# A change to a kernel

A Trainium2 kernel in Tile for eight cores. Each change is traced through the code before it is run; then its result is given, and at the end why.

## The reference

~~~python
import numpy as np
import jax
import jax.numpy as jnp
def _softmax(x, axis=-1):
    return jax.nn.softmax(x, axis=axis)
def _gelu(x):
    return jax.nn.gelu(x, approximate=True)
def _silu(x):
    return jax.nn.silu(x)
def _sigmoid(x):
    return jax.nn.sigmoid(x)
def _layernorm(x, axis=-1, eps=1e-05):
    m = jnp.mean(x, axis=axis, keepdims=True)
    v = jnp.var(x, axis=axis, keepdims=True)
    return (x - m) / jnp.sqrt(v + eps)
def _scatter_add(tgt, idx, src, axis=0):
    return tgt.at[idx].add(src)
def _segment_sum(src, seg, n):
    return jax.ops.segment_sum(src, seg, n)
kernel_name = 'mk_flamingo_gated_d1_seqx_r4_717db2'
def setup_float32(seed: int=0):
    np.random.seed(seed)
    _w = jnp.asarray
    def _rec_inputs():
        import jax
        import jax.numpy as jnp
        _rk = jax.random.key(0)
        x = -0.0002928 + 1 * jax.random.normal(jax.random.fold_in(_rk, 1), (4, 1024, 256), jnp.float32)
        _lenS = 1024 - jax.random.randint(jax.random.fold_in(_rk, 7), (4,), 0, max(1, 1024 // 4) + 1, jnp.int32)
        _lenS2 = 64 - jax.random.randint(jax.random.fold_in(_rk, 8), (4,), 0, max(1, 64 // 4) + 1, jnp.int32)
        _ctx_1024P = jax.random.normal(jax.random.fold_in(_rk, 11), (4, 16, 256), jnp.float32)
        _ctx_1024c = jax.random.dirichlet(jax.random.fold_in(_rk, 511), 0.3 * jnp.ones((16,), jnp.float32), (4, 64))
        _ctx_1024t = jnp.einsum('bsk,bkd->bsd', _ctx_1024c, _ctx_1024P)
        _ctx_1024t = _ctx_1024t * jax.lax.rsqrt(jnp.mean(jnp.square(_ctx_1024t)) + 1e-12) * 0.953939
        ctx_1024 = -1.39393e-06 + 0.999914 * (_ctx_1024t + 0.3 * jax.random.normal(jax.random.fold_in(_rk, 611), (4, 64, 256), jnp.float32))
        _g = jax.random.normal(jax.random.fold_in(_rk, 9001), (2, 1), jnp.float32)
        _g = jnp.sign(_g) * jnp.maximum(jnp.abs(_g), 1.0) + (_g == 0) * 1.0
        g_xattn = _g[0]
        g_ffn = _g[1]
        return (x, ctx_1024, g_xattn, g_ffn)
    x, ctx_1024, g_xattn, g_ffn = _rec_inputs()
    def _L0_xattn_setup():
        import jax, jax.numpy as jnp
        import numpy as np
        B, L, D_MODEL = (2, 512, 256)
        N_HEADS, D_K = (16, 64)
        key = jax.random.key(0)
        ks = jax.random.split(key, 8)
        std = float(np.sqrt(2.0 / (D_MODEL + D_K)))
        std_p = float(np.sqrt(1.0 / (N_HEADS * D_K)))
        return {'q': jax.random.normal(ks[0], (B, L, D_MODEL), jnp.float32), 'k': jax.random.normal(ks[1], (B, L, D_MODEL), jnp.float32), 'v': jax.random.normal(ks[2], (B, L, D_MODEL), jnp.float32), 'w_qs': jax.random.normal(ks[3], (N_HEADS, D_MODEL, D_K), jnp.float32) * std, 'w_ks': jax.random.normal(ks[4], (N_HEADS, D_MODEL, D_K), jnp.float32) * std, 'w_vs': jax.random.normal(ks[5], (N_HEADS, D_MODEL, D_K), jnp.float32) * std, 'w_proj': jax.random.normal(ks[6], (D_MODEL, N_HEADS * D_K), jnp.float32) * std_p, 'b_proj': jnp.zeros((D_MODEL,), jnp.float32)}
    _L0_xattn_all = _L0_xattn_setup()
    _L0_xattn_in = {k: v for k, v in _L0_xattn_all.items() if k in ('w_qs', 'w_ks', 'w_vs', 'w_proj', 'b_proj')}
    del _L0_xattn_all
    def _L0_ffn_setup():
        import jax, jax.numpy as jnp
        import numpy as np
        K = 2
        key = jax.random.key(0)
        k1, k2, k3, k4 = jax.random.split(key, 4)
        B, S, D, E, F = (2, 256, 256, 8, 1024)
        x = jax.random.normal(k1, (B, S, D), dtype=jnp.float32)
        gate_w = jax.random.normal(k2, (E, D), dtype=jnp.float32) * (1.0 / np.sqrt(D))
        w1 = jax.random.normal(k3, (E, D, F), dtype=jnp.float32) * (1.0 / np.sqrt(D))
        w2 = jax.random.normal(k4, (E, F, D), dtype=jnp.float32) * (1.0 / np.sqrt(F))
        return {'x': x, 'gate_w': gate_w, 'w1': w1, 'w2': w2}
    _L0_ffn_all = _L0_ffn_setup()
    _L0_ffn_in = {k: v for k, v in _L0_ffn_all.items() if k in ('gate_w', 'w1', 'w2')}
    del _L0_ffn_all
    return {'x': x, 'ctx_1024': ctx_1024, 'g_xattn': g_xattn, 'g_ffn': g_ffn, 'L0_xattn_w_qs': _L0_xattn_in['w_qs'], 'L0_xattn_w_ks': _L0_xattn_in['w_ks'], 'L0_xattn_w_vs': _L0_xattn_in['w_vs'], 'L0_xattn_w_proj': _L0_xattn_in['w_proj'], 'L0_xattn_b_proj': _L0_xattn_in['b_proj'], 'L0_ffn_gate_w': _L0_ffn_in['gate_w'], 'L0_ffn_w1': _L0_ffn_in['w1'], 'L0_ffn_w2': _L0_ffn_in['w2']}
def reference_float32(x, ctx_1024, g_xattn, g_ffn, L0_xattn_w_qs, L0_xattn_w_ks, L0_xattn_w_vs, L0_xattn_w_proj, L0_xattn_b_proj, L0_ffn_gate_w, L0_ffn_w1, L0_ffn_w2):
    import jax
    import jax.numpy as jnp
    def _L0_xattn_ref(q, k, v, w_qs, w_ks, w_vs, w_proj, b_proj):
        import jax, jax.numpy as jnp
        import numpy as np
        B, L, D_MODEL = (2, 512, 256)
        N_HEADS, D_K = (16, 64)
        qh = jnp.einsum('bld,hdk->hblk', q, w_qs)
        kh = jnp.einsum('bld,hdk->hblk', k, w_ks)
        vh = jnp.einsum('bld,hdk->hblk', v, w_vs)
        attn = jax.nn.softmax(jnp.einsum('hblk,hbmk->hblm', qh, kh), axis=-1)
        out = jnp.einsum('hblm,hbmk->hblk', attn, vh) * qh
        out = out.transpose(1, 2, 0, 3).reshape(q.shape[0], q.shape[1], -1)
        return out @ w_proj.T + b_proj
    def _L0_ffn_ref(x, gate_w, w1, w2):
        import jax, jax.numpy as jnp
        import numpy as np
        K = 2
        D = x.shape[-1]
        xt = x.reshape(-1, D)
        T = xt.shape[0]
        E = gate_w.shape[0]
        logits = jnp.einsum('td,ed->te', xt, gate_w)
        w_topk, sel = jax.lax.top_k(logits, K)
        w_topk = jax.nn.softmax(w_topk.astype(jnp.float32), axis=-1).astype(x.dtype)
        combine = jnp.zeros((T, E), dtype=x.dtype)
        combine = combine.at[jnp.arange(T)[:, None], sel].add(w_topk)
        h = jax.nn.silu(jnp.einsum('td,edf->tef', xt, w1))
        y = jnp.einsum('tef,efd->ted', h, w2)
        out = jnp.einsum('ted,te->td', y, combine)
        return out.reshape(x.shape)
    x = x + jnp.tanh(g_xattn[0]) * _L0_xattn_ref(_layernorm(x, axis=-1), ctx_1024, ctx_1024, L0_xattn_w_qs, L0_xattn_w_ks, L0_xattn_w_vs, L0_xattn_w_proj, L0_xattn_b_proj)
    x = x + jnp.tanh(g_ffn[0]) * _L0_ffn_ref(_layernorm(x, axis=-1), L0_ffn_gate_w, L0_ffn_w1, L0_ffn_w2)
    return x
_drawn_inputs = setup_float32
def setup_float32(seed=0):
    import zlib
    import numpy as np
    out = dict(_drawn_inputs(seed))
    spreads = {'L0_xattn_b_proj': (0.0, 0.1)}
    factors = {}
    for name, (base, spread) in spreads.items():
        noise = np.random.default_rng([zlib.crc32(name.encode()), seed]).standard_normal(out[name].shape)
        drawn = base * np.exp(spread * noise) if base else spread * noise
        out[name] = jnp.asarray(drawn.astype(out[name].dtype))
    for name, factor in factors.items():
        out[name] = (out[name] * factor).astype(out[name].dtype)
    return out
def setup_inputs():
    return {k: jnp.asarray(v).astype(jnp.bfloat16) for k, v in setup_float32(0).items()}
def reference(**inputs):
    out = reference_float32(**{k: v.astype(jnp.float32) for k, v in inputs.items()})
    return jax.tree.map(lambda v: v.astype(jnp.bfloat16), out)
~~~

## The kernel

This version passes the check below. Parts that the changes do not touch are left out, as marked.

~~~python
from concourse import bass, mybir
from concourse.libnrt import ArmIdentity
from concourse.replica_groups import get_dma_mask_from_physical
F32 = mybir.dt.float32
F16 = mybir.dt.float16
BF16 = mybir.dt.bfloat16
ACT = mybir.ActivationFunctionType
ALU = mybir.AluOpType
AX = mybir.AxisListType
PS = bass.MemoryType.PSUM
I32 = mybir.dt.int32
U32 = mybir.dt.uint32
NT = 4
CAP = 96
def input_shard_spec():
    return {
        "x": (("core_a", "core_b"), "hbm", None),
        "ctx_1024": (("core_a", "core_b"), None, None),
    }
def kernel(tc, ins, outs):
    nc = tc.nc
    x, ctx = ins["x"], ins["ctx_1024"]
# ... lines 23 to 26 left out
    with (
        tc.tile_pool(name="const", bufs=1) as cp,
        tc.tile_pool(name="act", bufs=1) as ap,
        tc.tile_pool(name="work", bufs=2) as wp_,
        tc.tile_pool(name="moe", bufs=2) as mo,
        tc.tile_pool(name="psum", bufs=1, space=PS, reuse_waits="tile") as ps,
    ):
        at_scope = tc.tile_pool(name="attn", bufs=1)
        at = at_scope.__enter__()
        def bank(shape, dtype, name, tag):
            return ps.tile(shape, dtype, name=name, tag=tag, bufs={"a": 2, "b": 2, "c": 1, "v": 2, "r": 1}[tag])
        def after(inst, earlier):
            tc.add_manual_dep(inst.ins, earlier.ins.name, mybir.DependencyInfo(mybir.DependencyClass.NoSync, mybir.DependencyReason.DATA),
                              reason="issue order")
        nc.scalar.preload_act_table_set("natural_log_exp_and_others")
        xs = cp.tile([128, NT, 256], BF16, name="xs")
# ... lines 43 to 45 left out
        cs = at.tile([64, 256], BF16, name="cs")
        nc.scalar.dma_start(out=cs[:], in_=ctx[:, :, :].rearrange("b m d -> (b m) d"))
        gx = cp.tile([128, 2], BF16, name="gx")
        nc.gpsimd.dma_start(out=gx[:, 0:1], in_=ins["g_xattn"][:].rearrange("(o d) -> o d", o=1).broadcast_to([128, 1]))
        nc.gpsimd.dma_start(out=gx[:, 1:2], in_=ins["g_ffn"][:].rearrange("(o d) -> o d", o=1).broadcast_to([128, 1]))
        wq_s = at.tile([128, 2, 1024], BF16, name="wq_s")
        wk_s = at.tile([128, 2, 1024], BF16, name="wk_s")
# ... lines 53 to 57 left out
        wv_s = at.tile([128, 2, 16, 64], BF16, name="wv_s")
        for c in range(2):
            nc.sync.dma_start(out=wv_s[:, c], in_=wv[:, c * 128:(c + 1) * 128, :].rearrange("h p k -> p h k"))
        wpT = at.tile([128, 8, 256], BF16, name="wpT")
        nc.sync.dma_start(out=wpT[:], in_=wp[:, :], transpose=True)
        w1_s = cp.tile([128, 8, 2, 1024], BF16, name="w1_s")
        w2_s = cp.tile([128, 8, 8, 256], BF16, name="w2_s")
# ... lines 65 to 67 left out
        warm = cp.tile([128, 512], BF16, name="warm")
        nc.vector.memset(warm[:], 0.0)
        idf = cp.tile([128, 128], F16, name="idf")
# ... lines 71 to 73 left out
        idb = cp.tile([128, 128], BF16, name="idb")
        nc.gpsimd.tensor_copy(idb[:], idf[:])
        epst = cp.tile([128, 1], F32, name="epst")
        nc.vector.memset(epst[:], 1e-5)
        kbd = at.tile([128, 8, 128], F16, name="kbd")
        nc.vector.memset(kbd[:], 0.0)
        vbd = at.tile([128, 8, 128], F16, name="vbd")
        nc.vector.memset(vbd[:], 0.0)
        mx = at.tile([128, NT, 128], BF16, name="mx")
        nc.vector.memset(mx[:], 0.0)
        bp_s = at.tile([128, 256], BF16, name="bp_s")
        nc.gpsimd.dma_start(out=bp_s[:], in_=bp[:].rearrange("(o d) -> o d", o=1).broadcast_to([128, 256]))
        gw_s = cp.tile([8, 256], BF16, name="gw_s")
        nc.gpsimd.dma_start(out=gw_s[:], in_=gw[:, :])
        nind = at.tile([128, 8, 2, 64], BF16, name="nind")
# ... lines 89 to 91 left out
        ones_bd = cp.tile([128, 128], F16, name="ones_bd")
# ... lines 93 to 95 left out
        ones_f = cp.tile([128, 128], F16, name="ones_f")
        nc.gpsimd.memset(ones_f[:], 1.0)
        ust = cp.tile([128, 128], F16, name="ust")
        nc.gpsimd.affine_select(out=ust[:], in_=ones_f[:], compare_op=ALU.is_gt, fill=0.0,
                                base=0, pattern=[[1, 128]], channel_multiplier=-1)
        io_i = cp.tile([128, CAP], I32, name="io_i")
        nc.gpsimd.iota(io_i[:], pattern=[[1, CAP]], base=1, channel_multiplier=0)
        io1 = cp.tile([128, CAP], F16, name="io1")
        nc.gpsimd.tensor_copy(io1[:], io_i[:])
        ip_i = cp.tile([128, 1], I32, name="ip_i")
        nc.gpsimd.iota(ip_i[:], pattern=[[0, 1]], base=1, channel_multiplier=1)
        sid = cp.tile([128, 1], F32, name="sid")
        nc.gpsimd.tensor_copy(sid[:], ip_i[:])
        ie_i = cp.tile([128, 2, 2, 8], I32, name="ie_i")
        nc.gpsimd.iota(ie_i[:], pattern=[[0, 2], [0, 2], [1, 8]], base=0, channel_multiplier=0)
        ioe = cp.tile([128, 2, 2, 8], F32, name="ioe")
        nc.gpsimd.tensor_copy(ioe[:], ie_i[:])
        eo_i = cp.tile([128, 2, 8], I32, name="eo_i")
        nc.gpsimd.iota(eo_i[:], pattern=[[0, 2], [CAP, 8]], base=-1, channel_multiplier=0)
        eoff = cp.tile([128, 2, 8], F32, name="eoff")
        nc.gpsimd.tensor_copy(eoff[:], eo_i[:])
        mhalf = cp.tile([128, 2], F32, name="mhalf")
        nc.gpsimd.memset(mhalf[:], -0.5)
        mone = cp.tile([128, 2], F32, name="mone")
        nc.gpsimd.memset(mone[:], -1.0)
        euler = cp.tile([128, 2], F32, name="euler")
        nc.gpsimd.memset(euler[:], 2.718281828459045)
        xn = at.tile([128, NT, 256], F16, name="xn")
        st1 = ap.tile([128, NT, 6], F32, name="st1")
        mv1 = ap.tile([128, NT, 2], F32, name="mv1")
        rs1 = ap.tile([128, NT], F32, name="rs1")
        def act_rstd(mv, rs, g):
            sl = slice(2 * g, 2 * g + 2)
            lv = wp_.tile([128, 2], F32, name="lv")
            nc.scalar.activation(lv[:], mv[:, sl, 1], ACT.Ln, bias=epst[:])
            nc.scalar.activation(rs[:, sl], lv[:], ACT.Exp, scale=-0.5)
# ... lines 132 to 139 left out
        tga = cp.tile([128, 2], F32, name="tga")
# ... lines 141 to 144 left out
        tg = cp.tile([128, 2], F32, name="tg")
        nc.vector.tensor_scalar(tg[:], tga[:], -2.0, 1.0, op0=ALU.mult, op1=ALU.add)
        bg = at.tile([128, 256], F32, name="bg")
        nc.gpsimd.tensor_scalar(bg[:], bp_s[:], tg[:, 0:1], None, op0=ALU.mult)
        xsb = at.tile([128, NT, 256], F32, name="xsb")
        for t in range(NT):
            nc.gpsimd.tensor_tensor(xsb[:, t, :], xs[:, t, :], bg[:], op=ALU.add)
        xnT = at.tile([128, 2, 512], F16, name="xnT")
        ctT = at.tile([128, 2, 128], BF16, name="ctT")
        gT = cp.tile([128, 2, 8], F16, name="gT")
        qT = at.tile([128, 8, 512], F16, name="qT")
        mxT = at.tile([128, 512], BF16, name="mxT")
        ao = at.tile([128, 8, 512], F16, name="ao")
        x1 = ap.tile([128, NT, 256], F16, name="x1")
        xn2 = ap.tile([128, NT, 256], F16, name="xn2")
        st2 = ap.tile([128, NT, 6], F32, name="st2")
        mv2 = ap.tile([128, NT, 2], F32, name="mv2")
        rs2 = ap.tile([128, NT], F32, name="rs2")
        lg = ap.tile([128, NT, 8], F32, name="lg")
        v8 = ap.tile([128, NT, 8], F32, name="v8")
        ix8 = ap.tile([128, NT, 8], U32, name="ix8")
        mk = ap.tile([128, NT, 2, 8], F32, name="mk")
        mskp = ap.tile([128, 2, 3, 8], F16, name="mskp")
        nc.gpsimd.memset(mskp[:], 0.0)
        cw = ap.tile([128, NT, 8], F32, name="cw")
        sidx = ap.tile([128, 2, 2], I32, name="sidx")
        swt = ap.tile([128, 2, 2], F32, name="swt")
        cnt = ap.tile([128, 2, 8], F32, name="cnt")
        rk = ap.tile([128, NT, 8], F32, name="rk")
        def transpose_xn(g):
            px = bank([128, 2, 256], F16, "px", "rv"[g])
            for c in range(2):
                for t in range(2):
                    nc.tensor.transpose(px[:, c, t * 128:(t + 1) * 128], xn[:, 2 * g + t, c * 128:(c + 1) * 128], idf[:])
            (nc.scalar.copy if g else nc.vector.tensor_copy)(xnT[:, :, g * 256:(g + 1) * 256], px[:])
        def keys(hf):
            pk = bank([128, 4, 64], F32, "pk", "c")
            for j in range(4):
                for c in range(2):
                    nc.tensor.matmul(pk[:, j, :], wk_s[:, c, (hf * 4 + j) * 128:(hf * 4 + j + 1) * 128], ctT[:, c, 0:64],
                                     start=(c == 0), stop=(c == 1))
            copy = nc.scalar.copy if hf else nc.vector.tensor_copy
            copy(kbd[0:64, hf * 4:hf * 4 + 4, 0:64], pk[0:64])
            copy(kbd[64:128, hf * 4:hf * 4 + 4, 64:128], pk[64:128])
        def queries(g, j0, eng=None, tag="v"):
            if True:
                pq = bank([128, 2, 256], F32, "pq", tag)
                for j in range(2):
                    for c in range(2):
                        nc.tensor.matmul(pq[:, j, :], wq_s[:, c, (j0 + j) * 128:(j0 + j + 1) * 128],
                                         xnT[:, c, g * 256:(g + 1) * 256], start=(c == 0), stop=(c == 1))
                (eng.tensor_copy if eng else nc.scalar.copy)(qT[:, j0:j0 + 2, g * 256:(g + 1) * 256], pq[:])
        s1s, pms = {}, {}
        def s1_pe(hf, t, tag="a"):
            s1 = s1s[hf, t] = bank([128, 4, 128], F32, "s1", tag)
            for j in range(4):
                nc.tensor.matmul(s1[:, j, :], qT[:, hf * 4 + j, t * 128:(t + 1) * 128], kbd[:, hf * 4 + j, :],
                                 start=True, stop=True)
        def max_dve(hf, t):
            nc.vector.tensor_reduce(mx[:, t, hf * 8:hf * 8 + 8], s1s[hf, t][:].rearrange("p j (h m) -> p (j h) m", h=2),
                                    axis=AX.X, op=ALU.max)
        def mx_pe(g):
            pm = pms[g] = bank([128, 2, 128], BF16, "pm", "a")
            for t in range(2):
                nc.tensor.transpose(pm[:, t, :], mx[:, 2 * g + t, :], idb[:])
        def mx_dve(g):
            nc.vector.tensor_copy(mxT[:, g * 256:(g + 1) * 256], pms[g][:].rearrange("p t m -> p (t m)"))
        exps, avs, lns, rcs, qss = {}, {}, {}, {}, {}
        def s2_pe(g, j0):
            tk = slice(g * 256, (g + 1) * 256)
            s2 = exps[g, j0] = bank([128, 2, 256], F32, "s2", "b")
            for j in range(2):
                nc.tensor.matmul(s2[:, j, :], kbd[:, j0 + j, :], qT[:, j0 + j, tk], start=(j == 0), stop=False,
                                 skip_group_check=True)
        def s2_max_pe(g, j0):
            for j in range(2):
                nc.tensor.matmul(exps[g, j0][:, j, :], nind[:, j0 + j].rearrange("p a m -> p (a m)"),
                                 mxT[:, g * 256:(g + 1) * 256], start=False, stop=True, skip_group_check=True)
        def exp_act(g, j0):
            pT = wp_.tile([128, 2, 256], F16, name="pT", bufs=5)
            nc.scalar.activation(pT[:], exps[g, j0][:], ACT.Exp)
            exps[g, j0] = pT
        def sm_pe(g, j0, tag="c"):
            pT = exps[g, j0]
            sm = lns[g, j0] = bank([128, 2, 256], F32, "sm", tag)
            nc.tensor.matmul(sm[:].rearrange("p j m -> p (j m)"), ones_bd[:], pT[:].rearrange("p j m -> p (j m)"),
                             start=True, stop=True)
        def av_pe(g, j0):
            pT = exps[g, j0]
            av = avs[g, j0] = bank([128, 2, 256], F32, "av", "a" if j0 == 6 or (g, j0) == (0, 4) else "v")
            for j in range(2):
                nc.tensor.matmul(av[:, j, :], vbd[:, j0 + j, :], pT[:, j, :], start=True, stop=True)
        def ln_act(g, j0):
            ls = wp_.tile([128, 2, 256], F32, name="ls", bufs=3)
            nc.scalar.activation(ls[:], lns[g, j0][:], ACT.Ln)
            lns[g, j0] = ls
        def rc_act(g, j0):
            rc = rcs[g, j0] = wp_.tile([128, 2, 256], F16, name="rc", bufs=4)
            nc.scalar.activation(rc[:], lns[g, j0][:], ACT.Exp, scale=-1.0)
        def qs_mul(g, j0, eng):
            qs = qss[g, j0] = wp_.tile([128, 2, 256], F16, name="qs", bufs=4)
            eng.tensor_tensor(qs[:], rcs[g, j0][:], qT[:, j0:j0 + 2, g * 256:(g + 1) * 256], op=ALU.mult)
        def ao_dve(g, j0, *js):
            tk = slice(g * 256, (g + 1) * 256)
            if not js:
                nc.vector.tensor_tensor(ao[:, j0:j0 + 2, tk], avs[g, j0][:], qss[g, j0][:], op=ALU.mult)
            for j in js:
                nc.vector.tensor_tensor(ao[:, j0 + j, tk], avs[g, j0][:, j, :], qss[g, j0][:, j, :], op=ALU.mult)
        pvs = {}
        def values_pe(n, tag="v"):
            pv = pvs[n] = bank([128, 4, 2, 64], F32, "pv", tag)
            for c in range(2):
                nc.tensor.matmul(pv[:].rearrange("p a b k -> p (a b) k"), ctT[:, c, :],
                                 wv_s[:, c, n * 8:n * 8 + 8, :], start=(c == 0), stop=(c == 1))
        def values_dve(n):
            nc.vector.tensor_copy(vbd[0:64, n * 4:n * 4 + 4, 0:64], pvs[n][0:64, :, 0, :])
            nc.vector.tensor_copy(vbd[64:128, n * 4:n * 4 + 4, 64:128], pvs[n][64:128, :, 1, :])
        def values(n, tag="v"):
            values_pe(n, tag)
            values_dve(n)
        def router_weights():
            gst = cp.tile([8, 6], F32, name="gst")
            gmv = cp.tile([8, 2], F32, name="gmv")
            gc = cp.tile([8, 256], F16, name="gc")
            nc.vector.bn_stats(gst[:], gw_s[:])
            nc.vector.bn_aggr(gmv[:], gst[:])
            nc.vector.tensor_scalar(gc[:], gw_s[:], gmv[:, 0:1], None, op0=ALU.subtract)
            pg = bank([128, 2, 8], F16, "pg", "b")
            for c in range(2):
                nc.tensor.transpose(pg[:, c, :], gc[:, c * 128:(c + 1) * 128], idf[0:8, 0:8])
            nc.vector.tensor_copy(gT[:], pg[:])
        rt = {}
        def pp_pe(g, *js):
            if js[0] == 0:
                rt["pp", g] = bank([128, 2, 256], F32, "pp", "rc"[g])
            for j in js:
                for t in range(2):
                    nc.tensor.matmul(rt["pp", g][:, t, :], ao[:, j, (2 * g + t) * 128:(2 * g + t + 1) * 128], wpT[:, j, :],
                                     start=(j == 0 and t == 0), stop=(j == 7), skip_group_check=True)
        def x1_dve(g):
            for t in range(2):
                nc.vector.scalar_tensor_tensor(x1[:, 2 * g + t, :], rt["pp", g][:, t, :], tg[:, 0:1], xsb[:, 2 * g + t, :],
                                               op0=ALU.mult, op1=ALU.add)
        def stats_dve(t):
            nc.vector.bn_stats(st2[:, t, :], x1[:, t, :])
        def rstd_dve(g):
            sl = slice(2 * g, 2 * g + 2)
            for t in (2 * g, 2 * g + 1):
                nc.vector.bn_aggr(mv2[:, t, :], st2[:, t, :])
            if g:
                ve = wp_.tile([128, 2], F32, name="ve")
                nc.gpsimd.tensor_scalar(ve[:], mv2[:, sl, 1], 1e-5, None, op0=ALU.add)
                nc.gpsimd.tensor_tensor(rs2[:, sl], ve[:], mhalf[:], op=ALU.pow)
            else:
                act_rstd(mv2, rs2, g)
        def xn2_dve(g):
            for t in (2 * g, 2 * g + 1):
                nc.vector.tensor_scalar(xn2[:, t, :], x1[:, t, :], mv2[:, t, 0:1], rs2[:, t:t + 1],
                                        op0=ALU.subtract, op1=ALU.mult)
        def px2_pe(g):
            px2 = rt["px2", g] = bank([128, 2, 2, 128], F16, "px2", "r")
            for t in range(2):
                for c in range(2):
                    nc.tensor.transpose(px2[:, t, c, :], x1[:, 2 * g + t, c * 128:(c + 1) * 128], idf[:])
        def xT2_dve(g):
            xT2 = rt["xT2", g] = wp_.tile([128, 2, 2, 128], F16, name="xT2")
            nc.vector.tensor_copy(xT2[:], rt["px2", g][:])
        def pl_pe(g):
            pl = rt["pl", g] = bank([128, 2, 8], F32, "pl", "r")
            for t in range(2):
                for c in range(2):
                    nc.tensor.matmul(pl[:, t, :], rt["xT2", g][:, t, c, :], gT[:, c, :], start=(c == 0), stop=(c == 1))
        def mask_dve(g):
            pl = rt["pl", g]
            msk = mskp[:, g, 1:3, :]
            for t in range(2):
                nc.vector.max(v8[:, 2 * g + t, :], pl[:, t, :])
            nc.vector.tensor_tensor(msk[:], pl[:], v8[:, 2 * g:2 * g + 2, 1:2].broadcast_to([128, 2, 8]), op=ALU.is_ge)
            if g:
                nc.vector.tensor_copy(lg[:, 2:4, :], pl[:])
        def pr_pe(g):
            pr = rt["pr", g] = bank([128, 2, 8], F32, "pr", "ar"[g])
            nc.tensor.matmul(pr[:], ust[:], mskp[:, g, 1:3, :], start=True, stop=False)
            nc.tensor.matmul(pr[:], ones_f[:], mskp[:, g, 0:2, :], start=False, stop=True)
        def rk_dve(g):
            nc.vector.scalar_tensor_tensor(rk[:, 2 * g:2 * g + 2, :], rt["pr", g][:], 1.0, mskp[:, g, 1:3, :],
                                           op0=ALU.add, op1=ALU.mult)
        def longest_list(g):
            pn = bank([128, 8], F32, "pn", "rc"[g])
            for t in range(2):
                nc.tensor.matmul(pn[:], ones_f[:], mskp[:, g, 1 + t, :], start=(t == 0), stop=(t == 1))
            nc.vector.tensor_copy(cnt[:, g], pn[:])
        scr = [nc.dram_tensor(f"rw_scr{g}", [32, 128], F16) for g in range(2)]
        rwB = [None, None]
        def keep_warm(n):
            pz = bank([128, 512], F32, "pz", "b")
            for i in range(n):
                nc.tensor.matmul(pz[:], warm[:, 0:128], warm[:], start=True, stop=True)
        def choices_dve(g):
            sl = slice(2 * g, 2 * g + 2)
            for t in (2 * g, 2 * g + 1):
                nc.vector.max_index(ix8[:, t, :], v8[:, t, :], lg[:, t, :] if g else rt["pl", 0][:, t, :])
            ixf = wp_.tile([128, 2, 2], F32, name="ixf")
            nc.vector.tensor_copy(ixf[:], ix8[:, sl, 0:2])
            nc.vector.tensor_tensor(mk[:, sl], ioe[:], ixf[:].unsqueeze(3).broadcast_to([128, 2, 2, 8]), op=ALU.is_equal)
        tb = {}
        def weights_pool(g):
            sl = slice(2 * g, 2 * g + 2)
            dm = wp_.tile([128, 2], F32, name="dm")
            nc.gpsimd.tensor_tensor(dm[:], v8[:, sl, 1], v8[:, sl, 0], op=ALU.subtract)
            nc.gpsimd.tensor_tensor(dm[:], dm[:], rs2[:, sl], op=ALU.mult)
            ed = wp_.tile([128, 2], F32, name="ed")
            nc.gpsimd.tensor_tensor(ed[:], euler[:], dm[:], op=ALU.pow)
            wt = tb["wt", g] = wp_.tile([128, 2, 2], F32, name="wt")
            nc.gpsimd.tensor_scalar(wt[:, 0], ed[:], 1.0, None, op0=ALU.add)
            nc.gpsimd.tensor_tensor(wt[:, 0], wt[:, 0], mone[:], op=ALU.pow)
            nc.gpsimd.tensor_scalar(wt[:, 0], wt[:, 0], tg[:, 1:2], None, op0=ALU.mult)
            nc.gpsimd.tensor_tensor(wt[:, 1], wt[:, 0], ed[:], op=ALU.mult)
        def table_pool(g):
            sl = slice(2 * g, 2 * g + 2)
            wt = tb["wt", g]
            rw = tb["rw", g] = wp_.tile([128, 2, 2, 8], F16, name="rw")
            nc.gpsimd.tensor_copy(rw[:, 0], rk[:, sl, :])
            wa = wp_.tile([128, 2, 8], F32, name="wa")
            wb = wp_.tile([128, 2, 8], F32, name="wb")
            nc.gpsimd.tensor_tensor(wa[:], mk[:, sl, 0, :], wt[:, 0].unsqueeze(2).broadcast_to([128, 2, 8]), op=ALU.mult)
            nc.gpsimd.tensor_tensor(wb[:], mk[:, sl, 1, :], wt[:, 1].unsqueeze(2).broadcast_to([128, 2, 8]), op=ALU.mult)
            nc.gpsimd.tensor_tensor(cw[:, sl, :], wa[:], wb[:], op=ALU.add)
            nc.gpsimd.tensor_copy(rw[:, 1], cw[:, sl, :])
        def table_pe(g):
            pt = tb["pt", g] = bank([32, 128], F16, "pt", "r")
            nc.tensor.transpose(pt[:], tb["rw", g][:].rearrange("p a t e -> p (a t e)"), idf[:])
        def table_dve(g):
            rwT = wp_.tile([32, 128], F16, name="rwT")
            nc.vector.tensor_copy(rwT[:], tb["pt", g][:])
            nc.sync.dma_start(out=scr[g][:, :], in_=rwT[:])
            rwB[g] = mo.tile([128, 8, 2, 2, 128], F16, name="rwB")
            sv = scr[g][:, :].rearrange("(a t e) p -> e a t p", a=2, e=8)
            for e in range(8):
                for a in range(2):
                    nc.sync.dma_start(out=rwB[g][:, e, a], in_=sv[e, a].unsqueeze(0).broadcast_to([128, 2, 128]))
        y_scr = nc.dram_tensor("y_scr", [8 * CAP, 256], F16)
        def slots_pool():
            mk0, rk0 = mk[:, 0:2], rk[:, 0:2, :]
            sel = wp_.tile([128, 2, 2, 2, 8], F32, name="sel")
            sl = wp_.tile([128, 2, 2, 8], F32, name="sl")
            nc.gpsimd.tensor_scalar(sl[:, 0], rk0, float(CAP), None, op0=ALU.min)
            nc.gpsimd.tensor_tensor(sl[:, 0], sl[:, 0], eoff[:], op=ALU.add)
            nc.gpsimd.tensor_scalar(sl[:, 1], rk0, float(CAP), None, op0=ALU.is_le)
            for a in range(2):
                nc.gpsimd.tensor_tensor(sel[:, a], mk0, sl[:, a].unsqueeze(2).broadcast_to([128, 2, 2, 8]), op=ALU.mult)
            tb["sel"] = sel
        def slots_dve():
            sr = tb["sr"] = wp_.tile([128, 2, 2, 2], F32, name="sr")
            nc.vector.tensor_reduce(sr[:].rearrange("p a t k -> p (a t k)"), tb["sel"][:].rearrange("p a t k e -> p (a t k) e"),
                                    axis=AX.X, op=ALU.add)
        def slots_end_pool():
            nc.gpsimd.tensor_copy(sidx[:], tb["sr"][:, 0])
            nc.gpsimd.tensor_tensor(swt[:], tb["sr"][:, 1], tb["wt", 0][:].rearrange("p k t -> p t k"), op=ALU.mult)
        ys, yTs, Ws = {}, {}, [[], []]
        xgs, hs = {}, {}
        Ps = {}
        def P_dve(g, e):
            P = Ps[g, e] = mo.tile([128, 2, CAP], F16, name="P", bufs=6)
            for t in range(2):
                nc.vector.tensor_scalar(P[:, t, :], io1[:], rk[:, 2 * g + t, e:e + 1], None, op0=ALU.is_equal)
        def xg_pe(g, e):
            xgp = xgs[g, e] = bank([128, 2, CAP], F32, "xgp", {(0, 0): "b", (0, 2): "r"}.get((g, e), "a"))
            for c in range(2):
                for t in range(2):
                    nc.tensor.matmul(xgp[:, c, :], xn2[:, 2 * g + t, c * 128:(c + 1) * 128], Ps[g, e][:, t, :],
                                     start=(t == 0), stop=(t == 1))
        def xg_dve(g, e):
            xg = mo.tile([128, 2, CAP], F16, name="xg", bufs=3)
            nc.vector.tensor_copy(xg[:], xgs[g, e][:])
            xgs[g, e] = xg
        def dispatch(g, e):
            P_dve(g, e)
            xg_pe(g, e)
            xg_dve(g, e)
        def hidden(g, e, tags="ab"):
            xg = xgs[g, e]
            h = hs[g, e] = mo.tile([128, 8, CAP], F16, name="h", bufs=3)
            for jj in range(2):
                ph = bank([128, 4, CAP], F32, "ph", tags[jj])
                for k in range(4):
                    j = jj * 4 + k
                    for c in range(2):
                        nc.tensor.matmul(ph[:, k, :], w1_s[:, e, c, j * 128:(j + 1) * 128], xg[:, c, :],
                                         start=(c == 0), stop=(c == 1))
                nc.scalar.activation(h[:, jj * 4:jj * 4 + 4, :], ph[:], ACT.Silu)
        def project(g, e):
            pyT = bank([128, 2, CAP], F32, "pyT", "v")
            for c in range(2):
                for j in range(8):
                    nc.tensor.matmul(pyT[:, c, :], w2_s[:, e, j, c * 128:(c + 1) * 128], hs[g, e][:, j, :],
                                     start=(j == 0), stop=(j == 7))
            yT = yTs[g, e] = mo.tile([128, 2, CAP], F16, name="yT", bufs=3)
            nc.scalar.copy(yT[:], pyT[:])
        def rows(g, e):
            py = bank([128, 256], F16, "py", "v")
            for c in range(2):
                nc.tensor.transpose(py[0:CAP, c * 128:(c + 1) * 128], yTs[g, e][:, c, :], idf[:])
            keep_rows(g, e, py)
        def project_rows(g, e):
            py = bank([128, 256], F32, "py", "v")
            for j in range(8):
                rt["py"] = nc.tensor.matmul(py[0:CAP], hs[g, e][:, j, :], w2_s[:, e, j, :], start=(j == 0), stop=(j == 7))
            keep_rows(g, e, py)
        def keep_rows(g, e, py):
            y = ys[g, e] = mo.tile([128, 256], F16, name=f"y{e}")
            nc.vector.tensor_copy(y[0:CAP], py[0:CAP])
            if g == 0:
                nc.sync.dma_start(out=y_scr[e * CAP:(e + 1) * CAP, :], in_=y[0:CAP])
        def weigh(g, e):
            W = mo.tile([128, 256], F16, name=f"W{e}")
            rb = rwB[g][0:CAP, e].rearrange("s a t p -> s a (t p)")
            nc.vector.scalar_tensor_tensor(W[0:CAP], rb[:, 0], sid[0:CAP], rb[:, 1], op0=ALU.is_equal, op1=ALU.mult)
            Ws[g].append(W)
        for i in range(10):
            pz = bank([128, 512], F32, "pz", "a")
            nc.tensor.matmul(pz[:], warm[:, 0:128], warm[:], start=True, stop=True)
        transpose_xn(0)
        pc = bank([128, 2, 64], BF16, "pc", "c")
        for c in range(2):
            nc.tensor.transpose(pc[:, c, :], cs[:, c * 128:(c + 1) * 128], idb[0:64, 0:64])
        nc.vector.tensor_copy(ctT[:, :, 0:64], pc[:])
        nc.vector.tensor_copy(ctT[:, :, 64:128], pc[:])
# ... lines 473 to 475 left out
        with tc.manual_schedule(engines=by_hand):
            pool, dve, act = nc.gpsimd, nc.vector, nc.scalar
            queries(0, 0)
            queries(0, 2)
# ... lines 480 to 488 left out
            queries(1, 2)
            s1_pe(1, 0, "b")
            s1_pe(1, 1, "b")
            max_dve(1, 0)
            max_dve(1, 1)
            queries(1, 4)
            queries(1, 6)
# ... lines 496 to 502 left out
            exp_act(0, 2)
            s1_pe(0, 2)
            max_dve(0, 2)
            sm_pe(0, 0)
            ln_act(0, 0)
            s2_pe(0, 4)
            s2_max_pe(0, 4)
            exp_act(0, 4)
            rc_act(0, 0)
            qs_mul(0, 0, pool)
            s1_pe(0, 3)
            max_dve(0, 3)
            sm_pe(0, 2, "r")
            ln_act(0, 2)
            s2_pe(0, 6)
            s2_max_pe(0, 6)
            exp_act(0, 6)
            rc_act(0, 2)
            qs_mul(0, 2, pool)
            s1_pe(1, 2)
            max_dve(1, 2)
            s1_pe(1, 3)
            max_dve(1, 3)
            sm_pe(0, 4)
            ln_act(0, 4)
            rc_act(0, 4)
            qs_mul(0, 4, pool)
            values(0)
            values_pe(1, "a")
            mx_pe(1)
            mx_dve(1)
            values_dve(1)
            sm_pe(0, 6, "r")
            ln_act(0, 6)
            rc_act(0, 6)
            s2_pe(1, 0)
            av_pe(0, 0)
            ao_dve(0, 0)
            s2_max_pe(1, 0)
            exp_act(1, 0)
            av_pe(0, 2)
            ao_dve(0, 2)
            s2_pe(1, 2)
            s2_max_pe(1, 2)
            exp_act(1, 2)
            qs_mul(0, 6, dve)
            av_pe(0, 4)
            ao_dve(0, 4)
            av_pe(0, 6)
            ao_dve(0, 6)
            pp_pe(0, 0)
            sm_pe(1, 0)
            ln_act(1, 0)
            rc_act(1, 0)
            qs_mul(1, 0, dve)
            pp_pe(0, 1)
            pp_pe(0, 2, 3)
            sm_pe(1, 2, "a")
            ln_act(1, 2)
            rc_act(1, 2)
            qs_mul(1, 2, pool)
            av_pe(1, 0)
            pp_pe(0, 4, 5)
            ao_dve(1, 0)
            pp_pe(0, 6, 7)
            x1_dve(0)
            s2_pe(1, 4)
# ... lines 570 to 614 left out
        ot = ap.tile([128, NT, 256], BF16, name="ot")
        at_scope.__exit__(None, None, None)
        with tc.tile_pool(name="tail", bufs=1, reuse_waits="tile") as tp:
            every = tp.tile([128, NT, 8, 256], BF16, name="every")
            flag = ap.tile([128, 1], I32, name="flag")
# ... lines 620 to 691 left out
            with tc.collective(replica_groups=[list(range(8))], shared_outs=[every[:]], sems=NT) as cc:
                yts = {}
                def fetch(t):
                    for k in range(2):
                        yt = yts[t, k] = tp.tile([128, 256], F16, name=f"yt{t}{k}")
                        nc.gpsimd.indirect_dma_start(out=yt[:], out_offset=None, in_=y_scr[:, :],
                                                     in_offset=bass.IndirectOffsetOnAxis(ap=sidx[:, t, k:k + 1], axis=0))
                def fetched(t):
                    ya = tp.tile([128, 256], F32, name=f"ya{t}")
                    nc.vector.scalar_tensor_tensor(ya[:], yts[t, 0][:], swt[:, t, 0:1], x1[:, t, :], op0=ALU.mult, op1=ALU.add)
                    nc.vector.scalar_tensor_tensor(ot[:, t, :], yts[t, 1][:], swt[:, t, 1:2], ya[:], op0=ALU.mult, op1=ALU.add)
                    nc.sync.dma_start(out=of[:, t, 0, :], in_=ot[:, t, :])
                def combine(t):
                    g = t // 2
                    acc = bank([128, 256], F32, "acc", "cr"[t % 2])
                    for e in range(8):
                        mm = nc.tensor.matmul(acc[:], Ws[g][e][0:CAP, (t % 2) * 128:(t % 2 + 1) * 128], ys[g, e][0:CAP],
                                         start=(e == 0), stop=(e == 7))
                        if e == 0:
                            after(mm, rt["py"])
                    summed = nc.vector.tensor_tensor(ot[:, t, :], acc[:], x1[:, t, :], op=ALU.add)
                    nc.scalar.dma_start(out=of[:, t, 0, :], in_=ot[:, t, :])
                    return summed
                def send(g):
                    for arm in tc.SwitchCoreId([mybir.EngineType.Pool], n=128):
                        rank = arm.logical % 8
                        root = arm.logical - rank
                        if rank == 0 and g == 0:
                            cc.wait_entry_barrier(synchronizes=[every[:]])
                        for t in (2 * g, 2 * g + 1):
                            if rank:
                                cc.remote_dma(every[:, t, rank, :], ot[:, t, :], remote_sem=cc.sems[t], pid=phys[root].pnc,
                                              routing_id=phys[root].rid,
                                              dma_engine_mask=get_dma_mask_from_physical(arm.pa.phys, phys[root].phys))
                            else:
                                n = sum(get_dma_mask_from_physical(phys[root + r].phys, arm.pa.phys).bit_count()
                                        for r in range(1, 8))
                                cc.wait_inc(cc.sems[t], n, acquire=[every[:, t]])
                def store(t):
                    return nc.sync.dma_start(out=of[:, t, 1:, :], in_=every[:, t, 1:, :])
                engines = mybir.ALL_ENGINES
                _, (longest,) = nc.values_load_multi_w_load_instructions(flag[0:1, 0:1], engines, min_val=0, max_val=256)
                with tc.If(longest > CAP):
                    wt0 = tb["wt", 0]
                    wab = tp.tile([128, 2, 2, 8], F32, name="wab")
# ... lines 737 to 740 left out
                    wov = tp.tile([128, NT, 8], F32, name="wov")
                    nc.vector.scalar_tensor_tensor(wov[:], rk[:], float(CAP), cw[:], op0=ALU.is_gt, op1=ALU.mult)
                    xo = tp.tile([128, 2, 512], F16, name="xo")
# ... lines 744 to 749 left out
                    le = tp.tile([128, 8], F32, name="le")
                    nc.vector.tensor_tensor(le[:], cnt[:, 0], cnt[:, 1], op=ALU.max)
                    over = tp.tile([128, 8], F32, name="over")
                    nc.vector.tensor_scalar(over[:], le[:], float(CAP), None, op0=ALU.is_gt)
                    n_f = tp.tile([128, 1], F32, name="n_f")
                    nc.vector.tensor_reduce(n_f[:], over[:], axis=AX.X, op=ALU.add)
                    lu = tp.tile([128, 8], F32, name="lu")
                    nc.vector.scalar_tensor_tensor(lu[:], le[:], 8.0, ioe[:, 0, 0, :], op0=ALU.mult, op1=ALU.add)
                    lv8 = tp.tile([128, 8], F32, name="lv8")
                    nc.vector.max(lv8[:], lu[:])
                    lix = tp.tile([128, 8], U32, name="lix")
                    nc.vector.max_index(lix[:], lv8[:], lu[:])
                    oi = tp.tile([128, 9], I32, name="oi")
# ... lines 763 to 765 left out
                    with tc.For_i(0, n_over) as i:
                        _, (e,) = nc.values_load_multi_w_load_instructions(oi[0:1, bass.ds(i, 1)], engines, min_val=0, max_val=7)
                        w1e, w2e = w1_s[:, bass.ds(e, 1)], w2_s[:, bass.ds(e, 1)]
                        ho = tp.tile([128, 8, 512], F16, name="ho")
# ... lines 770 to 782 left out
                with tc.manual_schedule(engines=by_hand - {mybir.EngineType.Pool}):
                    P_dve(1, 2)
                    for e in range(1, 8):
# ... lines 786 to 799 left out
                        if e == 3:
                            weigh(1, 0)
                        if e in (4, 5):
                            fetched(e - 4)
                        if e == 6:
                            weigh(1, 2)
                            weigh(1, 3)
                            weigh(1, 4)
                        if e == 7:
                            weigh(1, 6)
                        project(1, e - 1)
                        if e == 1:
                            P_dve(1, 5)
                        if e == 4:
                            weigh(1, 1)
                        if e == 5:
                            send(0)
                        if e == 6:
                            weigh(1, 5)
                        if e == 7:
                            weigh(1, 7)
                    project_rows(1, 7)
                    rows(1, 6)
# ... lines 823 to 827 left out
                tc.add_manual_dep(store(2).ins, last.ins.name, mybir.DependencyInfo(mybir.DependencyClass.Sync, mybir.DependencyReason.DATA),
# ... lines 829 to 831 left out
~~~

## The check

Each version is built for the chip and then run in the instruction-level simulator with its race detector on. The run must end, and the outputs must be finite and agree with the reference within bounds. A version can fail by a data race, a semaphore race, a deadlock, NaN or inf, wrong values, a read of memory that it has not written, or a refusal by the build. The simulator fills memory that was never written with NaN and refuses most reads of bytes that still belong to an earlier tile. Tile gives a tile its slot at its first write; tiles of one tag take their slots in the order in which the code first writes them, while other ready work may be reordered; a deadlock over slots is found when the kernel is built.

## Change 1, to the kernel above

~~~diff
--- before.py
+++ after.py
@@ -12,6 +12,7 @@
 U32 = mybir.dt.uint32
 NT = 4
 CAP = 96
+CHUNKS = -(-4 * CAP // 128)
 def input_shard_spec():
     return {
         "x": (("core_a", "core_b"), "hbm", None),
@@ -106,6 +107,11 @@
         nc.gpsimd.iota(ip_i[:], pattern=[[0, 1]], base=1, channel_multiplier=1)
         sid = cp.tile([128, 1], F32, name="sid")
         nc.gpsimd.tensor_copy(sid[:], ip_i[:])
+        iq_i = cp.tile([128, CHUNKS], I32, name="iq_i")
+        nc.gpsimd.iota(iq_i[:], pattern=[[128, CHUNKS]], base=0, channel_multiplier=1)
+        iq = cp.tile([128, CHUNKS], F32, name="iq")
+        nc.gpsimd.tensor_copy(iq[:], iq_i[:])
+        sidq = cp.tile([128, CHUNKS], F32, name="sidq")
         ie_i = cp.tile([128, 2, 2, 8], I32, name="ie_i")
         nc.gpsimd.iota(ie_i[:], pattern=[[0, 2], [0, 2], [1, 8]], base=0, channel_multiplier=0)
         ioe = cp.tile([128, 2, 2, 8], F32, name="ioe")
@@ -380,9 +386,18 @@
             nc.sync.dma_start(out=scr[g][:, :], in_=rwT[:])
             rwB[g] = mo.tile([128, 8, 2, 2, 128], F16, name="rwB")
             sv = scr[g][:, :].rearrange("(a t e) p -> e a t p", a=2, e=8)
-            for e in range(8):
-                for a in range(2):
-                    nc.sync.dma_start(out=rwB[g][:, e, a], in_=sv[e, a].unsqueeze(0).broadcast_to([128, 2, 128]))
+            for i in range(8):
+                if i >= 4:
+                    pieces = [(0, CAP, i)]
+                elif i < CHUNKS:
+                    cuts = sorted({i * 128, min(i * 128 + 128, 4 * CAP)} |
+                                  {m * CAP for m in range(4) if i * 128 < m * CAP < i * 128 + 128})
+                    pieces = [(lo - i * 128, hi - i * 128, lo // CAP) for lo, hi in zip(cuts, cuts[1:])]
+                else:
+                    continue
+                for lo, hi, e in pieces:
+                    for a in range(2):
+                        nc.sync.dma_start(out=rwB[g][lo:hi, i, a], in_=sv[e, a].unsqueeze(0).broadcast_to([hi - lo, 2, 128]))
         y_scr = nc.dram_tensor("y_scr", [8 * CAP, 256], F16)
         def slots_pool():
             mk0, rk0 = mk[:, 0:2], rk[:, 0:2, :]
@@ -401,7 +416,13 @@
         def slots_end_pool():
             nc.gpsimd.tensor_copy(sidx[:], tb["sr"][:, 0])
             nc.gpsimd.tensor_tensor(swt[:], tb["sr"][:, 1], tb["wt", 0][:].rearrange("p k t -> p t k"), op=ALU.mult)
-        ys, yTs, Ws = {}, {}, [[], []]
+        def slot_ids():
+            nc.gpsimd.tensor_scalar(sidq[:], iq[:], 1.0, None, op0=ALU.add)
+            for m in range(1, 4):
+                past = wp_.tile([128, CHUNKS], F32, name="past")
+                nc.gpsimd.tensor_scalar(past[:], iq[:], float(m * CAP), float(-CAP), op0=ALU.is_ge, op1=ALU.mult)
+                nc.gpsimd.tensor_tensor(sidq[:], sidq[:], past[:], op=ALU.add)
+        yTs, outs_of, Ws = {}, [[], []], [[], []]
         xgs, hs = {}, {}
         Ps = {}
         def P_dve(g, e):
@@ -439,27 +460,47 @@
                 for j in range(8):
                     nc.tensor.matmul(pyT[:, c, :], w2_s[:, e, j, c * 128:(c + 1) * 128], hs[g, e][:, j, :],
                                      start=(j == 0), stop=(j == 7))
-            yT = yTs[g, e] = mo.tile([128, 2, CAP], F16, name="yT", bufs=3)
-            nc.scalar.copy(yT[:], pyT[:])
+            if packed(g, e):
+                if e % 4 == 0:
+                    yTs[g, e // 4] = mo.tile([128, 2, 4 * CAP], F16, name="yTq", bufs=2)
+                nc.scalar.copy(yTs[g, e // 4][:, :, (e % 4) * CAP:(e % 4 + 1) * CAP], pyT[:])
+            else:
+                yT = yTs[g, "e", e] = mo.tile([128, 2, CAP], F16, name="yT", bufs=3)
+                nc.scalar.copy(yT[:], pyT[:])
+        def packed(g, e):
+            return g == 0 or e < 4
         def rows(g, e):
+            if not packed(g, e):
+                rows_of(g, yTs[g, "e", e], 0, CAP, f"y{e}")
+                return
+            for k in range(CHUNKS):
+                lo, hi = k * 128, min(k * 128 + 128, 4 * CAP)
+                if (hi - 1) // CAP == e % 4:
+                    rows_of(g, yTs[g, e // 4], lo, hi, f"yq{k}", e // 4 * 4 * CAP + lo)
+        def rows_of(g, yT, lo, hi, name, slot=None):
             py = bank([128, 256], F16, "py", "v")
             for c in range(2):
-                nc.tensor.transpose(py[0:CAP, c * 128:(c + 1) * 128], yTs[g, e][:, c, :], idf[:])
-            keep_rows(g, e, py)
+                nc.tensor.transpose(py[0:hi - lo, c * 128:(c + 1) * 128], yT[:, c, lo:hi], idf[:])
+            keep_rows(g, py, hi - lo, name, slot)
         def project_rows(g, e):
             py = bank([128, 256], F32, "py", "v")
             for j in range(8):
                 rt["py"] = nc.tensor.matmul(py[0:CAP], hs[g, e][:, j, :], w2_s[:, e, j, :], start=(j == 0), stop=(j == 7))
-            keep_rows(g, e, py)
-        def keep_rows(g, e, py):
-            y = ys[g, e] = mo.tile([128, 256], F16, name=f"y{e}")
-            nc.vector.tensor_copy(y[0:CAP], py[0:CAP])
+            keep_rows(g, py, CAP, f"y{e}")
+        def keep_rows(g, py, n, name, slot=None):
+            y = mo.tile([128, 256], F16, name=name)
+            nc.vector.tensor_copy(y[0:n], py[0:n])
+            outs_of[g].append((y, n))
             if g == 0:
-                nc.sync.dma_start(out=y_scr[e * CAP:(e + 1) * CAP, :], in_=y[0:CAP])
-        def weigh(g, e):
-            W = mo.tile([128, 256], F16, name=f"W{e}")
-            rb = rwB[g][0:CAP, e].rearrange("s a t p -> s a (t p)")
-            nc.vector.scalar_tensor_tensor(W[0:CAP], rb[:, 0], sid[0:CAP], rb[:, 1], op0=ALU.is_equal, op1=ALU.mult)
+                nc.sync.dma_start(out=y_scr[slot:slot + n, :], in_=y[0:n])
+        def weigh(g, i):
+            if i < 4 and i >= CHUNKS:
+                return
+            n = min(128, 4 * CAP - i * 128) if i < 4 else CAP
+            W = mo.tile([128, 256], F16, name=f"W{i}")
+            rb = rwB[g][0:n, i].rearrange("s a t p -> s a (t p)")
+            ids = sidq[0:n, i:i + 1] if i < 4 else sid[0:n]
+            nc.vector.scalar_tensor_tensor(W[0:n], rb[:, 0], ids, rb[:, 1], op0=ALU.is_equal, op1=ALU.mult)
             Ws[g].append(W)
         for i in range(10):
             pz = bank([128, 512], F32, "pz", "a")
@@ -503,6 +544,8 @@
             exp_act(0, 2)
             s1_pe(0, 2)
             max_dve(0, 2)
+            s1_pe(0, 3)
+            max_dve(0, 3)
             sm_pe(0, 0)
             ln_act(0, 0)
             s2_pe(0, 4)
@@ -510,8 +553,6 @@
             exp_act(0, 4)
             rc_act(0, 0)
             qs_mul(0, 0, pool)
-            s1_pe(0, 3)
-            max_dve(0, 3)
             sm_pe(0, 2, "r")
             ln_act(0, 2)
             s2_pe(0, 6)
@@ -534,33 +575,34 @@
             values_dve(1)
             sm_pe(0, 6, "r")
             ln_act(0, 6)
-            rc_act(0, 6)
             s2_pe(1, 0)
             av_pe(0, 0)
             ao_dve(0, 0)
             s2_max_pe(1, 0)
             exp_act(1, 0)
+            rc_act(0, 6)
             av_pe(0, 2)
             ao_dve(0, 2)
             s2_pe(1, 2)
             s2_max_pe(1, 2)
             exp_act(1, 2)
-            qs_mul(0, 6, dve)
             av_pe(0, 4)
             ao_dve(0, 4)
+            qs_mul(0, 6, dve)
             av_pe(0, 6)
             ao_dve(0, 6)
-            pp_pe(0, 0)
             sm_pe(1, 0)
             ln_act(1, 0)
             rc_act(1, 0)
+            pp_pe(0, 0)
+            pp_pe(0, 1)
             qs_mul(1, 0, dve)
-            pp_pe(0, 1)
             pp_pe(0, 2, 3)
             sm_pe(1, 2, "a")
             ln_act(1, 2)
             rc_act(1, 2)
             qs_mul(1, 2, pool)
+            slot_ids()
             av_pe(1, 0)
             pp_pe(0, 4, 5)
             ao_dve(1, 0)
@@ -704,10 +746,10 @@
                 def combine(t):
                     g = t // 2
                     acc = bank([128, 256], F32, "acc", "cr"[t % 2])
-                    for e in range(8):
-                        mm = nc.tensor.matmul(acc[:], Ws[g][e][0:CAP, (t % 2) * 128:(t % 2 + 1) * 128], ys[g, e][0:CAP],
-                                         start=(e == 0), stop=(e == 7))
-                        if e == 0:
+                    for i, (W, (y, n)) in enumerate(zip(Ws[g], outs_of[g], strict=True)):
+                        mm = nc.tensor.matmul(acc[:], W[0:n, (t % 2) * 128:(t % 2 + 1) * 128], y[0:n],
+                                              start=(i == 0), stop=(i == len(Ws[g]) - 1))
+                        if i == 0:
                             after(mm, rt["py"])
                     summed = nc.vector.tensor_tensor(ot[:, t, :], acc[:], x1[:, t, :], op=ALU.add)
                     nc.scalar.dma_start(out=of[:, t, 0, :], in_=ot[:, t, :])
@@ -803,7 +845,6 @@
                             fetched(e - 4)
                         if e == 6:
                             weigh(1, 2)
-                            weigh(1, 3)
                             weigh(1, 4)
                         if e == 7:
                             weigh(1, 6)
~~~

### Trace

1. The hunks, in order.
- `CHUNKS = -(-4 * CAP // 128)` is ceil(384/128) = 3.
- New const tiles `iq_i`, `iq`, `sidq`, each [128,3].
- `table_dve`: the DMAs into `rwB[g]` now fill packed chunks i = 0..2, skip 3, and fill 96 rows for i = 4..7.
- `slot_ids()` computes `sidq` on Pool with tag `past`. `ys` becomes the list `outs_of`.
- `project`, `packed`, `rows`, `rows_of`, `keep_rows`, `weigh`: packed `yTq` tiles, tags `yq0..yq2`, `W{i}`.
- `s1_pe(0, 3)` and `max_dve(0, 3)` are issued earlier.
- `rc_act(0, 6)`, `qs_mul(0, 6, dve)`, `pp_pe(0, 0)` and `pp_pe(0, 1)` move; `slot_ids()` is called.
- `combine` zips `Ws[g]` with `outs_of[g]`.
- `weigh(1, 3)` is removed.

2. Does `rwB` hold every row that `weigh` reads?
- i=0: cuts {0,96,128}, pieces (0,96,e0), (96,128,e1).
- i=1: cuts {128,192,256}, pieces (0,64,e1), (64,128,e2).
- i=2: cuts {256,288,384}, pieces (0,32,e2), (32,128,e3).
- i=3: `continue`.
- i=4..7: (0,96,i).

`weigh` reads `rwB[g][0:n, i]` with n = min(128, 384-128i) = 128 for i = 0, 1, 2, and 96 for i of 4 or more. All those rows are written. The source `sv[e, a].unsqueeze(0).broadcast_to([hi - lo, 2, 128])` matches the destination [hi-lo, 2, 128]. A repeated source is allowed for a DMA, and no destination element is named twice.

3. Are the slot ids right? `iq` at (p, k) is 128k+p. `sidq` starts at that plus 1 and loses 96 for each m in 1..3 where 128k+p >= 96m. At k=0, p=95 the id is 96; at p=96 it is 97-96 = 1. At k=1, p=64 (q=192) it is 193-192 = 1. At k=2, p=127 (q=383) it is 384-288 = 96. These agree with the pieces of step 2. Every operand is in SBUF, which Pool may use, and the one-column slice `sidq[0:n, i:i + 1]` is a per-partition scalar. `slot_ids()` is issued during attention, before the `weigh(1, ...)` calls. `past` has two slots for three uses; each is read by the very next Pool instruction, so no use needs a later one.

Could Q7 cores read each other's rows here? Every instruction is elementwise in its own partition, so core k reads only what core k wrote; that closes it.

4. Is the packed output complete? For e = 0..3, `project` writes columns 96e..96e+95 of one `yTq`, created at e%4 == 0. `rows` emits chunk k when `(hi - 1) // CAP == e % 4`: 127//96 = 1, 255//96 = 2, 383//96 = 3. So e=0 emits nothing, and e=1, 2, 3 emit chunks 0, 1, 2, whose last columns belong to the expert just projected, provided `rows` follows `project`. The `rows` calls inside the loops are in left-out lines. Each transpose takes [128,128] to `py[0:128, ...]`, and two of them in F16 fill 512 bytes of one bank. For g=0, `slot` is 384*(e//4)+lo, so `y_scr` rows 0..767 are all covered, 128 at a time.

5. Do the tags still turn? `yTq` has 2 slots and is created for (0,0), (0,1), (1,0). The third takes the slot of the first, whose last readers are the transposes of `rows(0, 3)`, needed already for `y_scr`. The yq tags inherit bufs=2 from `mo`: (0, first half), (0, second half), (1, first half). The first set has only the store to `y_scr` as reader. No cycle appears in the printed calls.

6. Space: `yTq` adds 2*2*384*2 = 3072 bytes per partition. Tags y0..y3 go (4*2*512 = 4096) and yq0..yq2 come (3072). W3 goes (1024). Net growth is about 1 KiB plus small constants; the whole total cannot be formed from what is printed.

7. Can the moved attention calls deadlock? Tag "a" keeps its order: s1(0,2), s1(0,3), then pv(1), pm(1). `rc_act(0, 6)` now follows `exp_act(1, 0)`, which waits for `s2_max_pe(1, 0)`; PE reaches that after `av_pe(0, 0)`, needing no rc(0,6). `qs_mul(0, 6, dve)` follows `ao_dve(0, 4)`, which needs only av(0,4) and qs(0,4). `pp_pe(0, 0)` takes tag "r" after sm(0,6), which `ln_act(0, 6)` has read. `sm_pe(1, 0)` takes "c" after sm(0,4), read by `ln_act(0, 4)`. For `ls`, 3 slots, ln(0,6) takes the slot of (0,0), long read. For `pT`, 5 slots, the sixth, (1,2), waits for `av_pe(0, 0)` and `sm_pe(0, 0)`, both issued earlier. No cycle.

8. Does `combine` pair each weight with its own rows? Before, it named both by expert: `Ws[g][e]` and `ys[g, e]`. Now both are in order of append. `Ws[1]`, from the printed calls: `weigh(1, 0)` at e=3, `weigh(1, 1)` at e=4, `weigh(1, 2)`, `weigh(1, 4)` and `weigh(1, 5)` at e=6, `weigh(1, 6)` and `weigh(1, 7)` at e=7. That is [0, 1, 2, 4, 5, 6, 7], seven entries. The old index `Ws[g][e]` suggests that no further weigh call is hidden, since these seven calls and the removed `weigh(1, 3)` were already a full set in order.

`outs_of[1]` is appended by `keep_rows`. Printed after the loop are `project_rows(1, 7)` and then `rows(1, 6)`. The loop's last trip issues `project(1, 6)`, and `yTs[1, "e", 6]` exists only from there, so its rows come last. The list therefore ends y7, y6, after yq0, yq1, yq2, y4, y5.

9. Following the pairs: index 5 is W6 with y7, index 6 is W7 with y6. `strict=True` compares lengths only, 7 and 7. Both n are 96, so `W[0:n, ...]` and `y[0:n]` have legal shapes. The matmul then gives a token routed to expert 6 at slot s the row s of expert 7's output, scaled by expert 6's weight, and the reverse. Could the error be zero? Slot lists of two experts hold different tokens, and w1, w2 differ per expert, so no. Tokens of tiles 2 and 3 that chose expert 6 or 7 get an unrelated vector at the full gated weight.

Could an unused slot bring NaN? Both y tiles have rows 0..95 written, so the values stay finite.

10. Other ends of the change: `combine` for g=0 is not seen; group 0 goes through `fetched`, and `y_scr` keeps its slot order. `keep_rows` with `slot=None` for g=0 would arise only from `project_rows(0, ...)`, which is not printed. `after(mm, rt["py"])` is still held on the first matmul.

11. Forecast: the certain fault on every schedule is the swapped pairing of experts 6 and 7 in `combine` for tiles 2 and 3, set by `project_rows(1, 7)` standing before `rows(1, 6)`. No race, cycle, unwritten read or illegal operand was found ahead of it. The run should end with finite outputs that differ from the reference.

Verdict before the run: it gives wrong values (chance of passing: 4 in 100).

### Result

The version gave wrong values.

~~~text
AssertionError: relative error 1.094089e-01 > 2e-2
assert 0.10940888714418459 < 0.02
~~~

## Trying a fix

Steps 8 and 9 found it: the relative error 1.094089e-01, above the bound 2e-2, is what `zip(Ws[g], outs_of[g], strict=True)` gives when W6 meets `y7` and W7 meets `y6`. Each weight must find its rows by name, whatever order the schedule appends them in.

~~~diff
--- before.py
+++ after.py
@@ -423,5 +423,5 @@
                 nc.gpsimd.tensor_scalar(past[:], iq[:], float(m * CAP), float(-CAP), op0=ALU.is_ge, op1=ALU.mult)
                 nc.gpsimd.tensor_tensor(sidq[:], sidq[:], past[:], op=ALU.add)
-        yTs, outs_of, Ws = {}, [[], []], [[], []]
+        yTs, outs_of, Ws = {}, [{}, {}], [[], []]
         xgs, hs = {}, {}
         Ps = {}
@@ -491,5 +491,5 @@
             y = mo.tile([128, 256], F16, name=name)
             nc.vector.tensor_copy(y[0:n], py[0:n])
-            outs_of[g].append((y, n))
+            outs_of[g][name] = (y, n)
             if g == 0:
                 nc.sync.dma_start(out=y_scr[slot:slot + n, :], in_=y[0:n])
@@ -502,5 +502,5 @@
             ids = sidq[0:n, i:i + 1] if i < 4 else sid[0:n]
             nc.vector.scalar_tensor_tensor(W[0:n], rb[:, 0], ids, rb[:, 1], op0=ALU.is_equal, op1=ALU.mult)
-            Ws[g].append(W)
+            Ws[g].append((W, f"yq{i}" if i < 4 else f"y{i}"))
         for i in range(10):
             pz = bank([128, 512], F32, "pz", "a")
@@ -747,5 +747,7 @@
                     g = t // 2
                     acc = bank([128, 256], F32, "acc", "cr"[t % 2])
-                    for i, (W, (y, n)) in enumerate(zip(Ws[g], outs_of[g], strict=True)):
+                    assert len(Ws[g]) == len(outs_of[g])
+                    for i, (W, name) in enumerate(Ws[g]):
+                        y, n = outs_of[g][name]
                         mm = nc.tensor.matmul(acc[:], W[0:n, (t % 2) * 128:(t % 2 + 1) * 128], y[0:n],
                                               start=(i == 0), stop=(i == len(Ws[g]) - 1))
~~~

`combine` now reads `y6` with W6 and `y7` with W7, and the packed chunks by `yq0` to `yq2`, with seven matmuls as before and the length comparison kept. No tile, slot or engine order is added. The remaining risks are a left-out line that reads `Ws` entries as bare tiles, and a second numerical fault in the packed rows that the swap hid. Both look unlikely. Chance of passing: 90 in 100.

The patched version passed the check.

The pass confirms that the swapped pairing was the only fault this check reports; the patched version was not run on a chip. The patch cures the fault at build time and gives up no overlap and no part of the change. Issuing `rows(1, 6)` before `project_rows(1, 7)`, or `weigh(1, 7)` before `weigh(1, 6)`, would also match the pairs. The hunks of change 1 were not tested singly.

## Why change 1 failed

Two lists paired by position need the same order of append. The old `combine` took rows by the key `ys[g, e]` and weights by place in a list whose calls for group 1 ran in expert order, so the order in which rows were finished did not matter. Equal lengths and legal shapes cannot show a swap. A chip would compute the same wrong sums, since the pairing is fixed when the program is built.

The trace in hindsight. Steps 8 and 9 decided it.

Step 8 is false in "Before, it named both by expert": `Ws[g]` was already a list filled by append, and only `ys` was keyed by expert. Its conclusion stands.

Step 7 is incomplete in "s1(0,2), s1(0,3), then pv(1), pm(1)": `s1_pe(1, 2)` and `s1_pe(1, 3)` also take tag "a" before pv(1). Its finding of no cycle survives.

Step 9 is false in "Slot lists of two experts hold different tokens": with two choices per token, one token may stand in both lists. The differing weights w1 and w2 suffice.

The places of y4 and y5, and `rows` following `project`, rest on left-out loop lines. The patched version finds rows by name, so the first of these no longer matters to the pairing. Its pass supports the packing, slot ids, tag turns and moved attention calls together, for the simulator.

To carry over. When a change replaces lookup by key with two lists paired by position, write out the order in which each list is appended to, including calls issued out of order at the loop's end; equal lengths and shapes prove nothing about the pairing.
